# A change to a kernel

A Trainium2 kernel in raw Bass. Each change is traced through the code before it is run; then its result is given, and at the end why.

## The inputs

From the reference program:

~~~python
kernel_name = 'mk_seq_preln_d1_jaxref_r4_3ba65b'
~~~

The reference program's inputs, by name, type and shape:

~~~text
L0_attn_x: float32 [32, 512, 256]
L0_attn_Wq: float32 [256, 256]
L0_attn_bq: float32 [256]
L0_attn_Wk: float32 [256, 256]
L0_attn_bk: float32 [256]
L0_attn_Wv: float32 [256, 256]
L0_attn_bv: float32 [256]
L0_attn_Wo: float32 [256, 256]
L0_attn_bo: float32 [256]
L0_attn_W1: float32 [256, 1024]
L0_attn_b1: float32 [1024]
L0_attn_W2: float32 [1024, 256]
L0_attn_b2: float32 [256]
L0_attn_ln1_w: float32 [256]
L0_attn_ln1_b: float32 [256]
L0_attn_ln2_w: float32 [256]
L0_attn_ln2_b: float32 [256]
L0_ffn_tile_sigs: float32 [8, 32]
L0_ffn_W: float32 [8, 256, 256]
L0_ffn_b: float32 [8, 256]
~~~

## The kernel

This version passes the check below. Parts that the changes do not touch are left out, as marked.

~~~python
from contextlib import ExitStack
import math
import numpy as np
import concourse.bass as bass
from concourse import mybir
F32 = mybir.dt.float32
F32R = mybir.dt.float32r
I32 = mybir.dt.int32
U32 = mybir.dt.uint32
ALU = mybir.AluOpType
ACT = mybir.ActivationFunctionType
AX_X = mybir.AxisListType.X
P = 128
NB, L, D = 32, 512, 256
NT = L // P
KD = D // P
NH, HD = 16, 16
NPAIR = NH // 2
DFF = 1024
NM = DFF // P
NE, DPOS = 8, 32
# ... lines 22 to 25 left out
LOWEST = float(np.finfo(np.float32).min)
VW = HD + 1
MAX_AT = 6
SCORES_AT = ((0, 0), (0, 1), (0, 2), (0, 3), (1, 0))
# ... lines 30 to 43 stand in the diff
MAX_ROW = 3 * HD
def shape_constants():
    r = np.arange(P)
    parts = {}
    parts["ident"] = np.eye(P)
    q, k = r[:, None], r[None, :]
    parts["mask"] = np.concatenate([np.where(k >= q, 0.0, MASKED), np.where(k <= q, 0.0, MASKED)], 1)
    for name, stack, part in (("sel_qh", Q_STACK, "hi"), ("sel_ql", Q_STACK, "lo"),
# ... lines 52 to 59 left out
        parts[name] = m.reshape(P, -1)
    kcol = np.zeros((P, 1))
    for par in range(2):
        kcol[64 * par + MAX_ROW:64 * par + MAX_ROW + 2] = -1.0
    parts["minus_one_rows"] = kcol
# ... lines 65 to 73 stand in the diff
    div = np.exp((np.arange(0, DPOS, 2, dtype=np.float32) *
                  np.float32(-math.log(10000.0) / DPOS)).astype(np.float64)).astype(np.float32)
    ang = pos * div
    code = np.zeros((L, DPOS), np.float32)
    code[:, 0::2], code[:, 1::2] = np.sin(ang), np.cos(ang)
    codeT = np.zeros((P, L))
    codeT[:DPOS] = code.T
    parts["position_code"] = codeT
    at, cols = {}, 0
    for name, a in parts.items():
        at[name] = (cols, cols + a.shape[1])
        cols += a.shape[1]
    return np.ascontiguousarray(np.concatenate(list(parts.values()), 1).astype(np.float32)), at
def build(nc, x, Wq, bq, Wk, bk, Wv, bv, Wo, bo, W1, b1, W2, b2, ln1_w, ln1_b, ln2_w, ln2_b,
          sigs, We, be, consts, at, scratch, out):
    ctx = ExitStack()
    with ctx:
        def sb(name, shape, dt=F32):
            return ctx.enter_context(nc.sbuf_tensor(name, shape, dt))
        def sem(name):
            return ctx.enter_context(nc.semaphore(name))
        score_bank = [ctx.enter_context(nc.psum_tensor(f"score_bank{i}", [P, 512], F32)) for i in range(4)]
        ffn_bank = [ctx.enter_context(nc.psum_tensor(f"ffn_bank{i}", [P, 512], F32)) for i in range(2)]
        mix_bank = [ctx.enter_context(nc.psum_tensor(f"mix_bank{i}", [P, 512], F32)) for i in range(2)]
        input_bank = score_bank[0:2]
        select_bank = [score_bank[0:2] + ffn_bank, ffn_bank + score_bank[2:4]]
        ident = sb("ident", [P, P])
# ... lines 101 to 109 left out
        w2 = sb("w2", [P, NM, D])
# ... lines 111 to 116 left out
        x_in = sb("x_in", [P, NT, D])
# ... lines 118 to 123 left out
        nT_h = sb("nT_h", [P, KD, L], F32R)
        nT_l = sb("nT_l", [P, KD, L], F32R)
        qk_h = sb("qk_h", [P, 2, L], F32R)
        qk_l = sb("qk_l", [P, 2, L], F32R)
        q_pad = sb("q_pad", [P, NPAIR, 2, L], F32R)
        k_stack = sb("k_stack", [P, NPAIR, L], F32R)
        v_ones = sb("v_ones", [P, NT, NH * VW + HD])
        probs = sb("probs", [P, 4, 7 * 2 * P])
        ctxT = sb("ctxT", [P, 4, L])
        cn_h = sb("cn_h", [P, KD, L], F32R)
        cn_l = sb("cn_l", [P, KD, L], F32R)
# ... lines 135 to 143 left out
        mv2 = sb("mv2", [P, NT, 2])
        var1 = sb("var1", [P, 2, NT])
        scale1 = sb("scale1", [P, 2, NT])
        minus_mean1 = sb("minus_mean1", [P, NT])
# ... lines 148 to 161 stand in the diff
        wqkv_raw = staged[:, 0:KD * 3 * D].rearrange("p (k n) -> p k n", k=KD)
        wo_raw = staged[:, 1536:1536 + KD * D].rearrange("p (k n) -> p k n", k=KD)
        w1_raw = staged[:, 2048:2048 + KD * DFF].rearrange("p (k n) -> p k n", k=KD)
        route = staged[:, 4096:4096 + 1024]
        ncst = consts.shape[1]
        cst = stage2[:, 0:ncst]
        assert ncst <= NM * L
        def const(name):
            return cst[:, at[name][0]:at[name][1]]
        LEAD = 1
        loaded = sem("loaded")
        dve_step = sem("dve_step")
        pool_step = sem("pool_step")
        setup_mm = sem("setup_mm")
        setup_dve = sem("setup_dve")
        ready = sem("ready")
        PER = {}
        def counted(name, n):
            s = sem(name)
            PER[id(s)] = n
            return s
        x_loaded = counted("x_loaded", 16)
        x_used = counted("x_used", 1)
# ... lines 185 to 210 left out
        ctxq_ready = counted("ctxq_ready", NT)
# ... lines 212 to 221 left out
        n2Th_done = counted("n2Th_done", KD)
        n2Tl_done = counted("n2Tl_done", KD)
        up_ready = counted("up_ready", NM)
# ... lines 225 to 231 stand in the diff
        bn1_step = counted("bn1_step", NT)
        maxhi_step = counted("maxhi_step", 4)
# ... lines 234 to 237 left out
        sign_done = sem("sign_done")
        def until(eng, s, b, k):
            eng.wait_ge(s, b * PER[id(s)] + k)
        passed = {"DVE": sem("passed_by_dve"), "Pool": sem("passed_by_pool")}
# ... lines 242 to 254 stand in the diff
        p2_rstd = sem("p2_rstd")
# ... lines 256 to 283 stand in the diff
                                     .rearrange("p (c e) -> p c e", e=NE) for i in (0, 32, 64))
        r_small = route[:, at_small + 96:at_small + 108].rearrange("p (a c) -> p a c", c=NT)
# ... lines 286 to 293 stand in the diff
        def col(v, n):
# ... lines 295 to 302 stand in the diff
            sp.dma_start(x_in[:, :, :], x_rows[0]).then_inc(x_loaded, 16)
            sp.dma_start(cst, consts).then_inc(loaded, 16)
            sp.dma_start(wqkv_raw[:, :, 0:D], Wq.rearrange("(k p) n -> p k n", p=P)).then_inc(loaded, 16)
            sp.dma_start(wqkv_raw[:, :, D:2 * D], Wk.rearrange("(k p) n -> p k n", p=P)).then_inc(loaded, 16)
            sp.dma_start(wqkv_raw[:, :, 2 * D:], Wv.rearrange("(k p) n -> p k n", p=P)).then_inc(loaded, 16)
            sp.dma_start(wo_raw, Wo.rearrange("(k p) n -> p k n", p=P)).then_inc(loaded, 16)
            sp.dma_start(w1_raw, W1.rearrange("(k p) n -> p k n", p=P)).then_inc(loaded, 16)
            sp.dma_start(w2[:, :, :], W2.rearrange("(k p) n -> p k n", p=P)).then_inc(loaded, 16)
            sp.dma_start(qkv_bias[:, 0:2], col(bq, 2), allow_slow_non_contiguous=True).then_inc(loaded, 16)
            sp.dma_start(qkv_bias[:, 2:4], col(bk, 2), allow_slow_non_contiguous=True).then_inc(loaded, 16)
            sp.dma_start(qkv_bias[:, 4:6], col(bv, 2), allow_slow_non_contiguous=True).then_inc(loaded, 16)
            sp.dma_start(b1_col[:, :], col(b1, NM), allow_slow_non_contiguous=True).then_inc(loaded, 16)
            for i, v in enumerate((ln1_w, ln1_b, ln2_w, ln2_b)):
                sp.dma_start(ln_col[:, i, :], col(v, KD), allow_slow_non_contiguous=True).then_inc(loaded, 16)
            for row, v in ((bo_row, bo), (b2_row, b2)):
                sp.dma_start(row[:, :], v.partition_broadcast(P)).then_inc(loaded, 16)
            sp.dma_start(route[0:DPOS, 0:NE], sigs.rearrange("t p -> p t"), allow_slow_non_contiguous=True).then_inc(loaded, 16)
            sp.dma_start(ident[:, :], consts[:, at["ident"][0]:at["ident"][1]]).then_inc(loaded, 16)
            def attention(b, ahead):
                if ahead:
                    until(sp, x_used, b, 1)
                    sp.dma_start(x_in[:, :, :], x_rows[b + 1]).then_inc(x_loaded, 16)
                for half in range(2):
                    until(sp, maxT_done, b, half + 1)
                    for par in range(2):
                        for part in range(2):
                            row = 64 * par + MAX_ROW + part
                            src = 8 * par + 4 * part
                            sp.dma_start(
# ... lines 332 to 341 stand in the diff
            with sp.Fori(1, NB - 1) as b:
                attention(b, True)
                finish(b - 1)
# ... lines 345 to 355 stand in the diff
            nc.gpsimd.memset(minus_half[:, :, :], -0.5).then_inc(pool_step, 1)
            nc.gpsimd.memset(eps_col[:, :], EPS).then_inc(pool_step, 1)
            nc.gpsimd.memset(all_ones[:, :].bitcast(F32), 1.0).then_inc(pool_step, 1)
            nc.gpsimd.memset(q_pad[:, :, :, :].bitcast(F32), 0.0).then_inc(pool_step, 1)
            pool.wait_ge(pool_step, 1)
            nc.gpsimd.memset(v_ones[:, :, 0:NH * VW].rearrange("p t (h w) -> p t h w", w=VW)[:, :, :, 0:1],
# ... lines 362 to 381 left out
            def norm2(c):
# ... lines 383 to 388 left out
                for t in range(NT):
                    nc.gpsimd.tensor_scalar(normed[:, t, :], x2[:, t, :], minus_mean2[:, t:t + 1], scale2[:, t:t + 1],
                                            ALU.add, ALU.mult).then_inc(n2_ready, 1)
            def residual2(c):
                until(pool, n2_ready, c, NT)
                apart(pool, "Pool")
                nc.gpsimd.tensor_tensor(x2[:, :, :], x2[:, :, :], x_b2[:, :, :], ALU.add).then_inc(residual_ready, 1)
            def residuals(b):
# ... lines 397 to 399 left out
                for t in range(NT):
                    nc.gpsimd.tensor_tensor(x_b2[:, t, :], x_in[:, t, :], b2_row[:, :], ALU.add)
                for t in range(NT):
                    last = nc.gpsimd.tensor_scalar(x1[:, t, :], x_in[:, t, :], minus_mean1[:, t:t + 1],
                                                   scale1[:, 0, t:t + 1], ALU.add, ALU.mult)
                last.then_inc(x_used, 1)
                until(pool, x_used, b, 1)
                apart(pool, "Pool")
# ... lines 408 to 413 stand in the diff
                    apart(pool, "Pool")
                    blocks = probs[:, p % 4, 0:12 * P].rearrange("p (a h q) -> p a h q", h=2, q=P)
                    same, after = blocks[:, :, 0, :], blocks[:, :, 1, :]
                    last = probs[:, p % 4, 12 * P:14 * P].rearrange("p (a q) -> p a q", q=P)
                    for part, n, sign in ((same, 6, 1), (last, 2, 1), (after, 6, -1)):
                        done = nc.gpsimd.affine_select(
                            out=part, in_=part, compare_op=ALU.is_ge, fill=0.0,
# ... lines 421 to 429 left out
            with pool.Fori(1, NB - 1) as b:
                norm2(b - 1)
# ... lines 432 to 475 stand in the diff
            nc.scalar.activation(route[0:DPOS, 8:16], route[0:DPOS, 0:NE], ACT.Sign).then_inc(sign_done, 1)
            act.wait_ge(ready, 2)
            def round_banks(c, ready_sem, banks, dst, done_sem):
                for k in range(KD):
                    until(act, ready_sem, c, k + 1)
                    nc.scalar.activation(dst[:, k, :], banks[k][:, :], ACT.Copy).then_inc(done_sem, 1)
            def qk_hi(b, g):
                for i in range(2):
                    until(act, qk_ready, b, 2 * g + i + 1)
                    nc.scalar.activation(qk_h[:, i, :], ffn_bank[i][:, :], ACT.Identity,
                                         bias=qkv_bias[:, 2 * i + g:2 * i + g + 1]).then_inc(qkh_done, 1)
            def values(b):
                for u in range(2):
                    until(act, v_ready, b, u + 1)
                    dst = v_ones[:, 2 * u:2 * u + 2, 0:NH * VW].rearrange("p t (h w) -> p t h w", w=VW)[:, :, :, 1:VW]
                    nc.scalar.activation(dst, ffn_bank[u][:, :].rearrange("p (t h d) -> p t h d", t=2, d=HD),
                                         ACT.Copy).then_inc(v_done, 1)
            def stacks_out(b, pairs):
                for p in pairs:
# ... lines 495 to 497 left out
                    nc.scalar.activation(q_pad[64:P, p, 1, :], bank[64:P, :], ACT.Copy).then_inc(qsel_done, 1)
                    if p in ACT_K:
                        until(act, sel_ready, b, 2 * p + 2)
                        nc.scalar.activation(k_stack[:, p, :], select_bank[p // 4][(2 * p + 1) % 4][:, :], ACT.Identity,
                                             bias=minus_one_rows[:, 0:1]).then_inc(ksel_by_act, 1)
            def gelu(c, m):
                until(act, up_ready, c, m + 1)
                nc.scalar.activation(hidden[:, m, :], ffn_bank[m % 2][:, :], ACT.Gelu_apprx_tanh,
                                     bias=b1_col[:, m:m + 1]).then_inc(gelu_done, 1)
            def max_out(b, half):
# ... lines 508 to 510 left out
                nc.scalar.activation(maxT[:, :], mix_bank[half][0:16, :], ACT.Copy).then_inc(maxT_done, 1)
            def exps(b, p):
                for kc in range(NT):
                    until(act, sT_ready, b, NT * p + kc + 1)
                    if kc == 0 and p >= 4 and p % 2 == 0:
                        until(act, ctx_ready, b, p // 2 - 1)
# ... lines 517 to 527 stand in the diff
                    values(b)
# ... lines 529 to 535 stand in the diff
                if c is not None:
                    round_banks(c, n2T_ready, mix_bank, cn_h, n2Th_done)
# ... lines 538 to 549 left out
                if ahead:
                    round_banks(b + 1, nT_ready, input_bank, nT_h, nTh_done)
            round_banks(0, nT_ready, input_bank, nT_h, nTh_done)
            iteration(0, None, True)
            with act.Fori(1, NB - 1) as b:
# ... lines 555 to 582 stand in the diff
            def link(ins):
                steps[0] += 1
                ins.then_inc(dve_step, 1)
                dve.wait_ge(dve_step, steps[0])
            def stats(b):
                until(dve, x_loaded, b, 16)
                for t in range(NT):
                    nc.vector.bn_stats(stats1[:, t, :], x_in[:, t, :]).then_inc(bn1_step, 1)
# ... lines 591 to 629 left out
            nc.vector.tensor_tensor(r_onehot, r_cand, spread(r_small[:, 1, :]), ALU.is_equal).then_inc(setup_dve, 1)
# ... lines 631 to 638 left out
            for e in range(NE - 1):
                link(nc.vector.tensor_tensor(r_start[:, e + 1:e + 2], r_start[:, e:e + 1], r_groups[:, e:e + 1],
                                             ALU.add))
            link(nc.vector.memset(r_gexp, 0.0))
            for e in range(1, NE):
                link(nc.vector.scalar_tensor_tensor(r_gexp, const("unit_iota"), r_start[:, e:e + 1], r_gexp,
                                                    ALU.is_ge, ALU.add))
            nc.vector.tensor_copy(unit_expert[:, :], r_gexp)
            link(nc.vector.tensor_scalar(r_start, r_start, float(SLOTS), None, ALU.mult))
# ... lines 648 to 653 stand in the diff
            link(nc.vector.tensor_copy(r_small[:, 1, :], r_int[:, NT:2 * NT]))
            link(nc.vector.scalar_tensor_tensor(r_small[:, 2, :], r_small[:, 1, :], -float(SLOTS), r_small[:, 0, :],
                                                ALU.mult, ALU.add))
            for c in range(NT):
                nc.vector.tensor_scalar(r_row[:, c, :], const("slot_of_row"), r_small[:, 2, c:c + 1], None,
                                        ALU.is_equal)
                last = nc.vector.tensor_scalar(r_group[:, c, :], const("unit_iota"), r_small[:, 1, c:c + 1],
                                               const("position_plus_1")[:, c:c + 1], ALU.is_equal, ALU.mult)
# ... lines 662 to 673 stand in the diff
                until(dve, hi_done, c, k + 1)
                nc.vector.tensor_tensor(lo[:, k, :], banks[k][:, :], hi[:, k, :].bitcast(F32), ALU.subtract)\
                    .then_inc(lo_done, 1)
            def rest_of_banks(c, banks, hi, hi_done, lo, lo_done):
                for k in range(KD):
                    rest_of_bank(c, k, banks, hi, hi_done, lo, lo_done)
            def normalise(c):
                for t in range(NT):
                    until(dve, ctxq_ready, c, t + 1)
                    heads = score_bank[t][:, :].rearrange("p (h w) -> p h w", w=32)
                    nc.vector.reciprocal(inv_sum[:, t, :].unsqueeze(2), heads[:, :, 0:1]).then_inc(inv_step, 1)
# ... lines 685 to 706 left out
            def aggregate2(c):
# ... lines 708 to 714 left out
                nc.vector.tensor_scalar(var2[:, :], mv2[:, :, 1], EPS, None, ALU.add).then_inc(mv2_ready, 1)
            def k_stack_of(b, p):
# ... lines 717 to 719 left out
                nc.vector.tensor_scalar(k_stack[:, p, :], select_bank[p // 4][(2 * p + 1) % 4][:, :],
                                        minus_one_rows[:, 0:1], None, ALU.add).then_inc(ksel_done, 1)
            def head_max(b, h):
                until(dve, s_ready, b, h + 1)
                apart(dve, "DVE")
                for t in range(NT):
                    bank = score_bank[2 * (h % 2) + t // 2]
                    c0 = 2 * P * (t % 2)
                    lo = P if t == 0 else 0
                    block_ = bank[:, c0 + lo:c0 + 2 * P]
                    last = nc.vector.tensor_tensor_reduce(
                        out=block_, in0=block_, in1=mask[:, lo:2 * P],
                        scale=1.0, scalar=LOWEST, op0=ALU.add, op1=ALU.max, accum_out=row_max[:, t, h:h + 1])
                last.then_inc(max_done, 1)
            def max_split(b, half):
# ... lines 735 to 738 left out
                for par in range(2):
                    until(dve, maxhi_step, b, 2 * half + par + 1)
                    hi = max_hi[:, :, half, par, :].bitcast(F32)
# ... lines 742 to 745 left out
            def outputs(c, u):
                if u == 0:
                    until(dve, residual_ready, c, 1)
                    dve.wait_ge(y_free, LEAD + c)
                until(dve, down_ready, c, u + 1)
                nc.vector.tensor_tensor(y[:, 2 * u:2 * u + 2, :].rearrange("p t d -> p (t d)"),
                                        ffn_bank[u][:, :],
                                        x2[:, 2 * u:2 * u + 2, :].rearrange("p t d -> p (t d)"), ALU.add)\
                    .then_inc(y_done, 1)
# ... lines 755 to 775 stand in the diff
                    qk_lo(b, 0, 1)
                if c is not None:
                    normalise(c)
                if c is not None:
                    rest_of_banks(c, mix_bank, cn_h, cTh_done, cn_l, cTl_done)
# ... lines 781 to 788 left out
                    after_attention(c, 1)
                    aggregate2(c)
# ... lines 791 to 797 stand in the diff
                    qk_lo(b, 1, 1)
                    head_max(b, 1)
# ... lines 800 to 822 left out
                if b is not None:
                    save_ctx(b, 2)
                    if ahead:
                        rest_of_banks(b + 1, input_bank, nT_h, nTh_done, nT_l, nTl_done)
                    save_ctx(b, 3)
            rest_of_banks(0, input_bank, nT_h, nTh_done, nT_l, nTl_done)
            iteration(0, None, True)
            with dve.Fori(1, NB - 1) as b:
# ... lines 831 to 841 stand in the diff
                    dve.wait_ge(p2_bn, m * RUN + (j + 1))
                    apart(dve, "DVE")
# ... lines 844 to 866 stand in the diff
                    nc.vector.tensor_tensor(
                        rows_out[i % 2][:, 2 * u:2 * u + 2, :].rearrange("p t d -> p (t d)"),
# ... lines 869 to 890 stand in the diff
            pe.wait_ge(loaded, 16 * NLOAD)
            for m in range(6):
                for k in range(KD):
                    mm(score_bank[0][:, m:m + 1], wqkv_raw[:, k, P * m:P * m + P], ln_col[:, 1, k:k + 1],
# ... lines 895 to 922 left out
            def split_product(out, pairs):
                terms = [(a[0], a[2]) for a in pairs] + [(a[1], a[2]) for a in pairs] + [(a[0], a[3]) for a in pairs]
# ... lines 925 to 938 left out
            def context_to_rows(c):
                until(pe, ctx_saved, c, 4)
                for t in range(NT):
# ... lines 942 to 944 left out
                    last.then_inc(ctxq_ready, 1)
# ... lines 946 to 1003 left out
            def scores(b, h, c):
# ... lines 1005 to 1013 left out
                for t in range(NT):
                    bank = score_bank[2 * (h % 2) + t // 2]
                    c0 = 2 * P * (t % 2)
                    lo = P if t == 0 else 0
# ... lines 1018 to 1068 left out
            def context(b, g):
# ... lines 1070 to 1074 left out
                for kc in range(NT):
                    n = 2 * P if kc < NT - 1 else P
                    for j in range(4):
                        slot = 2 * (g % 2) + j // 2
                        r0 = 4 * P * kc + n * (j % 2)
                        last = mm(mix_bank[g % 2][32 * j:32 * j + 32, P * kc:P * kc + n],
                                  v_ones[:, kc, VW * (4 * g + j):VW * (4 * g + j) + 32],
                                  probs[:, slot, r0:r0 + n], start=kc == 0, stop=kc == NT - 1,
# ... lines 1083 to 1089 stand in the diff
                    if e >= 4:
                        pe.wait_ge(p2_weights, e - 3)
# ... lines 1092 to 1098 stand in the diff
                    project_qk(b, 0)
                if c is not None:
                    context_to_rows(c)
# ... lines 1102 to 1156 left out
            with pe.Fori(1, NB - 1) as b:
                iteration(b, b - 1, True)
            iteration(NB - 1, NB - 2, False)
# ... lines 1160 to 1188 stand in the diff
        "L0_ffn_tile_sigs", "L0_ffn_W", "L0_ffn_b"]
def kernel(**inputs):
    import concourse.bacc as bacc
# ... lines 1192 to 1194 left out
    for name in _INS:
        a = np.ascontiguousarray(inputs[name])
        arrays[f"in_{name}"] = a
        args.append(nc.dram_tensor(f"in_{name}", a.shape, mybir.dt.from_np(a.dtype), kind="ExternalInput").ap())
# ... lines 1199 to 1205 stand in the diff
    return r.results[0]["out_rows"].reshape(NB, L, D)
~~~

## The check

Each version is built for the chip and then run in the instruction-level simulator with its race detector on. The run must end, and the outputs must be finite and agree with the reference within bounds. A version can fail by a data race, a semaphore race, a deadlock, NaN or inf, wrong values, a read of memory that it has not written, or a refusal by the build. The simulator fills memory that was never written with NaN and refuses most reads of bytes that still belong to an earlier tile.

## Change 1, to the kernel above

~~~diff
--- before.py
+++ after.py
@@ -30,14 +30,13 @@
 STATS_AT = 5
 DOWN_AT = (0, 0, 1, 2, 2, 4, 6, 7)
 ACT_K = (4,)
-SLOTS = 16
-QUADS = P // SLOTS
-RUN = NB // QUADS
-assert RUN == NT
+SLOTS = 4
+RUN = 4
 DEPTH = 8
-AHEAD = 4
-NUNIT = -(-((L + NE * (SLOTS - 1)) // SLOTS) // DEPTH) * DEPTH
-NCOL = NUNIT + 2 * DEPTH
+NUNIT = -(-(-(-(L + NE * (SLOTS - 1)) // SLOTS)) // RUN)
+NCOL = (NUNIT + DEPTH) * RUN
+TAIL = NUNIT % DEPTH
+assert SLOTS * NB == P
 EMPTY = float(1 << 20)
 Q_STACK = ("hi", "lo", "hi")
 K_STACK = ("hi", "hi", "lo")
@@ -65,9 +64,8 @@
     parts["before"] = (q < k).astype(np.float32)
     parts["ones"] = np.ones((P, P))
     parts["unit_iota"] = np.broadcast_to(np.arange(NCOL), (P, NCOL))
-    parts["slot_of_row"] = np.broadcast_to(r // QUADS, (P, P))
-    parts["first_run"] = (r % QUADS - QUADS)[:, None]
-    parts["first_row"] = (L * RUN * (r % QUADS))[:, None] + L * np.arange(RUN)[None, :] - 1
+    parts["slot_of_row"] = np.broadcast_to(r // NB, (P, P))
+    parts["first_row"] = (L * (r % NB) - 1)[:, None]
     parts["position_plus_1"] = r[:, None] + P * np.arange(NT)[None, :] + 1
     parts["expert_rank"] = np.broadcast_to(NE - np.arange(NE), (P, NT, NE)).reshape(P, -1)
     pos = np.arange(L, dtype=np.float32)[:, None]
@@ -148,14 +146,14 @@
         minus_mean2 = sb("minus_mean2", [P, NT])
         var2 = sb("var2", [P, NT])
         scale2 = sb("scale2", [P, NT])
-        row_index = sb("row_index", [P, NCOL, 1 + RUN], I32)
-        gather_rows = sb("gather_rows", [P, DEPTH], I32)
+        row_index = sb("row_index", [P, NCOL], I32)
         scatter_rows = sb("scatter_rows", [P, 2, RUN], I32)
+        y_rows = sb("y_rows", [P, NT], I32)
         unit_expert = sb("unit_expert", [P, NCOL], I32)
-        unit_scale = sb("unit_scale", [P, 2, NT])
-        unit_std = sb("unit_std", [P, 2, NT])
+        unit_scale = sb("unit_scale", [P, RUN, NT])
+        unit_std = sb("unit_std", [P, RUN, NT])
         eps_col = sb("eps_col", [P, 1])
-        unit_shift = sb("unit_shift", [P, 2, NT])
+        unit_shift = sb("unit_shift", [P, RUN, NT])
         assert NH * VW + HD >= (NH - 1) * VW + 32
         staged = probs[:, :, :].rearrange("p a b -> p (a b)")
         stage2 = hidden[:, :, :].rearrange("p a b -> p (a b)")
@@ -225,7 +223,8 @@
         gelu_done = counted("gelu_done", NM)
         down_ready = counted("down_ready", 2)
         y_done = counted("y_done", 2)
-        y_stored = counted("y_stored", 16)
+        y_stored = counted("y_stored", 16 * NT)
+        y_rows_step = counted("y_rows_step", 1)
         y_free = sem("y_free")
         inv_step = counted("inv_step", NT)
         bn2_step = counted("bn2_step", NT)
@@ -242,13 +241,14 @@
         def apart(eng, name):
             eng.sem_inc(passed[name], 1)
         p2_zeroed = sem("p2_zeroed")
+        slots_zeroed = counted("slots_zeroed", 16)
         p2_raw = sem("p2_raw")
+        p2_bias_raw = sem("p2_bias_raw")
         p2_tr = sem("p2_tr")
-        p2_hi = sem("p2_hi")
         p2_bias = sem("p2_bias")
+        p2_bias_ready = sem("p2_bias_ready")
         p2_weights = sem("p2_weights")
-        p2_gather_rows = sem("p2_gather_rows")
-        p2_gather = [sem(f"p2_gather{i}") for i in range(DEPTH)]
+        p2_load = [sem(f"p2_load{i}") for i in range(DEPTH)]
         p2_bn = sem("p2_bn")
         p2_mv = sem("p2_mv")
         p2_std = sem("p2_std")
@@ -256,28 +256,39 @@
         p2_scale = sem("p2_scale")
         p2_norm = sem("p2_norm")
         p2_nT = sem("p2_nT")
-        p2_nTh = sem("p2_nTh")
-        p2_nTl = sem("p2_nTl")
+        p2_copied = sem("p2_copied")
         p2_y = sem("p2_y")
         p2_scatter_rows = sem("p2_scatter_rows")
         p2_out = sem("p2_out")
+        P2_LEAD = 4
         p2_scatter = [sem(f"p2_scatter{i}") for i in range(2)]
         HL = NE * KD * D
-        we_raw = staged[:, 0:HL].rearrange("p (e o d) -> p e o d", e=NE, o=KD)
-        pads = q_pad[:, :, :, :].rearrange("p a b c -> p (a b c)")
-        we_h = pads[:, 0:HL].rearrange("p (e k o) -> p e k o", e=NE, k=KD)
-        we_l = pads[:, HL:2 * HL].rearrange("p (e k o) -> p e k o", e=NE, k=KD)
+        def pair_of_experts(v):
+            return v.rearrange("p (e o d) -> p e o d", e=2, o=KD)
+        we_raw = [pair_of_experts(v) for v in (
+            v_ones[:, :, :].rearrange("p a b -> p (a b)")[:, 0:2 * KD * D],
+            staged[:, HL + NE * D:HL + NE * D + 2 * KD * D],
+            x_in[:, :, :].rearrange("p t d -> p (t d)"),
+            ctxT[:, :, :].rearrange("p a b -> p (a b)")[:, 0:2 * KD * D])]
+        we_T = staged[:, 0:HL]
+        we_of = we_T.rearrange("p (e k o) -> p e k o", e=NE, k=KD)
         bias_parts = k_stack[:, :, :].rearrange("p a b -> p (a b)")[:, 0:NE * D]
         bias_of = bias_parts.rearrange("p (e o) -> p e o", e=NE)
         bias_raw = staged[:, HL:HL + NE * D]
         BIAS_LO = 32
         all_ones = sb("all_ones", [P, P], F32R)
-        rows_in = [(stage2, staged)[i // AHEAD][:, RUN * D * (i % AHEAD):RUN * D * (i % AHEAD + 1)]
-                   .rearrange("p (j d) -> p j d", j=RUN) for i in range(DEPTH)]
+        unit_cols = RUN * D
+        spare = ctxT[:, :, :].rearrange("p a b -> p (a b)")
+        rows_in = [v.rearrange("p (j d) -> p j d", j=RUN) for v in
+                   [stage2[:, unit_cols * i:unit_cols * (i + 1)] for i in range(4)] +
+                   [spare[:, 0:unit_cols], spare[:, unit_cols:2 * unit_cols],
+                    x_in[:, :, :].rearrange("p t d -> p (t d)"), staged[:, HL + NE * D:HL + NE * D + unit_cols]]]
+        assert len(rows_in) == DEPTH
         rows_out = [y, x2]
         unit_normed = [normed, x1]
         p2_banks = [ffn_bank, score_bank[0:2]]
-        p2_T = [(nT_h, nT_l), (cn_h, cn_l)]
+        p2_T = [w2[:, 4 * i:4 * i + 4, :].rearrange("p m d -> p (m d)").rearrange("p (k c) -> p k c", k=KD)
+                for i in range(2)]
         b_wide = route[:, 16:16 + KD * P].rearrange("p (k n) -> p k n", k=KD)
         at_small = 16 + KD * P
         r_score, r_cand, r_onehot = (route[:, at_small + i:at_small + i + NT * NE]
@@ -286,8 +297,8 @@
         r_groups = route[:, at_small + 108:at_small + 116]
         r_start = route[:, at_small + 116:at_small + 124]
         r_gexp = route[:, at_small + 124:at_small + 124 + NCOL]
-        r_tmp = route[:, at_small + 272:at_small + 272 + NCOL]
-        assert NCOL <= 128
+        r_tmp = route[:, at_small + 300:at_small + 300 + NCOL]
+        assert 124 + NCOL <= 300 and at_small + 300 + NCOL <= 1024
         r_int = sb("r_int", [P, 8], I32)
         r_row = staged[:, 5120:5120 + NT * P].rearrange("p (c n) -> p c n", c=NT)
         r_group = staged[:, 5632:5632 + NT * NCOL].rearrange("p (c n) -> p c n", c=NT)
@@ -295,8 +306,10 @@
             return v.rearrange("(m p) -> p m", p=P)
         NLOAD = 19
         x_rows = x.rearrange("b (t p) d -> b p t d", p=P)
-        y_rows = scratch.rearrange("(t p) (b d) -> b p t d", t=NT, b=NB)
-        scratch_runs = scratch.rearrange("l (q r) -> (l q) r", q=QUADS)
+        scratch_rows = scratch.rearrange("a (b d) -> (a b) d", b=NB)
+        batch_slots = scratch.rearrange("a (b d) -> b a d", b=NB)
+        zero_row = consts[DPOS:DPOS + 1, at["position_code"][0]:at["position_code"][0] + D]
+        unit_rows = scratch.rearrange("(m j a) (b d) -> m (a b) j d", j=RUN, a=SLOTS, b=NB)
         block = ctx.enter_context(nc.Block())
         @block.sync
         def _(sp):
@@ -332,10 +345,10 @@
                                 q_pad[row:row + 1, 4 * half:4 * half + 4, par, :].bitcast(F32),
                                 maxT[src:src + 4, :],
                             ).then_inc(max_rows[half], 16)
+                nslots = NUNIT * RUN * SLOTS
+                sp.dma_start(batch_slots[b, 0:nslots], zero_row.broadcast_to([nslots, D])).then_inc(slots_zeroed, 16)
             def finish(c):
-                until(sp, y_done, c, 2)
-                sp.dma_start(y_rows[c], y[:, :, :]).then_inc(y_stored, 16)
-                until(sp, y_stored, c, 16)
+                until(sp, y_stored, c, 16 * NT)
                 sp.sem_inc(y_free, 1)
             sp.sem_inc(y_free, LEAD)
             attention(0, True)
@@ -345,11 +358,30 @@
             attention(NB - 1, False)
             finish(NB - 2)
             until(sp, ctx_ready, NB - 1, 4)
-            sp.dma_start(staged[:, 0:HL].rearrange("p (e o d) -> p e o d", e=NE, o=KD),
-                         We.rearrange("e (o p) d -> p e o d", p=P)).then_inc(p2_raw, 16)
+            until(sp, x_used, NB - 1, 1)
+            for i in range(3):
+                sp.dma_start(we_raw[i], We[2 * i:2 * i + 2].rearrange("e (o p) d -> p e o d", p=P))\
+                    .then_inc(p2_raw, 16)
             for part in (0, BIAS_LO):
-                sp.dma_start(bias_raw[part:part + 1, :], be.rearrange("(a e) o -> a (e o)", a=1)).then_inc(p2_raw, 16)
+                sp.dma_start(bias_raw[part:part + 1, :], be.rearrange("(a e) o -> a (e o)", a=1))\
+                    .then_inc(p2_bias_raw, 16)
+            until(sp, ctxq_ready, NB - 1, NT)
+            sp.dma_start(we_raw[3], We[6:8].rearrange("e (o p) d -> p e o d", p=P)).then_inc(p2_raw, 16)
             finish(NB - 1)
+            sp.wait_ge(p2_tr, NE)
+            def load_unit(m, i):
+                sp.dma_start(rows_in[i], unit_rows[m]).then_inc(p2_load[i], 16)
+            for m in range(DEPTH):
+                load_unit(m, m)
+            with sp.Fori(DEPTH, NUNIT - TAIL, DEPTH) as n0:
+                for i in range(DEPTH):
+                    sp.wait_ge(p2_out, 2 * n0 + (2 * (i - DEPTH) + P2_LEAD + 2))
+                    load_unit(n0 + i, i)
+            for i in range(TAIL):
+                sp.wait_ge(p2_out, 2 * (NUNIT - TAIL + i - DEPTH) + P2_LEAD + 2)
+                load_unit(NUNIT - TAIL + i, i)
+            for i in range(DEPTH):
+                sp.wait_ge(p2_load[i], 16 * (NUNIT // DEPTH + (1 if i < TAIL else 0)))
         @block.gpsimd
         def _(pool):
             nc.gpsimd.memset(v_ones[:, :, :], 0.0).then_inc(pool_step, 1)
@@ -408,6 +440,21 @@
                 for t in range(NT):
                     last = nc.gpsimd.tensor_tensor(x1[:, t, :], x1[:, t, :], bo_row[:, :], ALU.add)
                 last.then_inc(x1_ready, 1)
+            def next_rows(c):
+                pool.wait_ge(y_free, LEAD + c)
+                apart(pool, "Pool")
+                nc.gpsimd.tensor_scalar(y_rows[:, :], y_rows[:, :], 1.0, None, ALU.add).then_inc(y_rows_step, 1)
+            def store(c):
+                until(pool, y_rows_step, c, 1)
+                apart(pool, "Pool")
+                until(pool, y_done, c, 2)
+                apart(pool, "Pool")
+                until(pool, slots_zeroed, c, 16)
+                apart(pool, "Pool")
+                for t in range(NT):
+                    nc.gpsimd.indirect_dma_start(
+                        scratch_rows, bass.IndirectOffsetOnAxis(ap=y_rows[:, t:t + 1].bitcast(U32), axis=0),
+                        y[:, t, :], None, bounds_check=NUNIT * RUN * SLOTS * NB - 1, oob_is_err=False).then_inc(y_stored, 16)
             def masks(b):
                 for p in range(NPAIR):
                     until(pool, exp_done, b, NT * (p + 1))
@@ -432,44 +479,37 @@
                 residual2(b - 1)
                 residuals(b)
                 norm1(b + 1)
+                next_rows(b - 1)
                 masks(b)
+                store(b - 1)
             norm2(NB - 2)
             residual2(NB - 2)
             residuals(NB - 1)
+            next_rows(NB - 2)
             masks(NB - 1)
+            store(NB - 2)
             nc.gpsimd.memset(bias_parts.bitcast(F32), 0.0).then_inc(p2_zeroed, 1)
             norm2(NB - 1)
             residual2(NB - 1)
-            def gather(m, i):
-                pool.wait_ge(p2_gather_rows, m + 1)
-                apart(pool, "Pool")
-                nc.gpsimd.indirect_dma_start(
-                    rows_in[i].rearrange("p j d -> p (j d)"), None, scratch_runs,
-                    bass.IndirectOffsetOnAxis(ap=gather_rows[:, i:i + 1].bitcast(U32), axis=0),
-                    bounds_check=L * QUADS - 1, oob_is_err=False).then_inc(p2_gather[i], 16)
+            next_rows(NB - 1)
+            store(NB - 1)
             def scatter(n, i):
                 pool.wait_ge(p2_scatter_rows, n + 1)
                 apart(pool, "Pool")
-                pool.wait_ge(p2_out, 2 * n + 2)
+                pool.wait_ge(p2_out, 2 * n + (P2_LEAD + 2))
                 apart(pool, "Pool")
                 for j in range(RUN):
                     nc.gpsimd.indirect_dma_start(
                         out, bass.IndirectOffsetOnAxis(ap=scatter_rows[:, i % 2, j:j + 1].bitcast(U32), axis=0),
                         rows_out[i % 2][:, j, :], None,
                         bounds_check=NB * L - 1, oob_is_err=False).then_inc(p2_scatter[i % 2], 16)
-            until(pool, y_stored, NB - 1, 16)
-            for m in range(AHEAD):
-                gather(m, m)
-            pool.wait_ge(p2_tr, NE)
-            apart(pool, "Pool")
-            with pool.Fori(0, NUNIT, DEPTH) as n0:
+            with pool.Fori(0, NUNIT - TAIL, DEPTH) as n0:
                 for i in range(DEPTH):
-                    gather(n0 + (i + AHEAD), (i + AHEAD) % DEPTH)
                     scatter(n0 + i, i)
+            for i in range(TAIL):
+                scatter(NUNIT - TAIL + i, i)
             for i in range(2):
                 pool.wait_ge(p2_scatter[i], 16 * RUN * (NUNIT // 2))
-            for i in range(DEPTH):
-                pool.wait_ge(p2_gather[i], 16 * (NUNIT // DEPTH + (1 if i < AHEAD else 0)))
         @block.scalar
         def _(act):
             act.wait_ge(loaded, 16 * NLOAD)
@@ -517,11 +557,11 @@
                     n = 4 * P if kc < NT - 1 else 2 * P
                     nc.scalar.activation(probs[:, p % 4, 4 * P * kc:4 * P * kc + n], score_bank[kc][:, 0:n],
                                          ACT.Exp, scale=SCALE).then_inc(exp_done, 1)
-            def weights_hi():
+            def weights_out():
                 for i in range(NE):
                     act.wait_ge(p2_tr, i + 1)
-                    dst = we_h.rearrange("p e k o -> p (e k o)")[:, 512 * i:512 * i + 512]
-                    nc.scalar.activation(dst, score_bank[i % 4][:, :], ACT.Copy).then_inc(p2_hi, 1)
+                    nc.scalar.activation(we_T[:, KD * D * i:KD * D * i + KD * D], score_bank[i % 4][:, :], ACT.Copy)\
+                        .then_inc(p2_weights, 1)
             def iteration(b, c, ahead):
                 if b is not None:
                     qk_hi(b, 0)
@@ -529,7 +569,7 @@
                 if c is not None:
                     round_banks(c, cT_ready, mix_bank, cn_h, cTh_done)
                 if b is None:
-                    weights_hi()
+                    weights_out()
                 if b is not None:
                     stacks_out(b, range(0, 4))
                     qk_hi(b, 1)
@@ -555,28 +595,42 @@
                 iteration(b, b - 1, True)
             iteration(NB - 1, NB - 2, False)
             iteration(None, NB - 1, False)
+            def unit_sqrt(m, i):
+                act.wait_ge(p2_mv, m + 1)
+                nc.scalar.activation(unit_std[:, i % RUN, :], mv2[:, :, 1], ACT.Sqrt, bias=eps_col[:, :])\
+                    .then_inc(p2_std, 1)
             def unit_norm(m, i):
-                act.wait_ge(p2_mv, m + 1)
-                nc.scalar.activation(unit_std[:, i % 2, :], mv2[:, :, 1], ACT.Sqrt, bias=eps_col[:, :])\
-                    .then_inc(p2_std, 1)
                 act.wait_ge(p2_scale, m + 1)
                 if not (isinstance(m, int) and m < 2):
                     act.wait_ge(p2_nT, (m - 1) * KD)
                 for j in range(RUN):
                     last = nc.scalar.activation(unit_normed[i % 2][:, j, :], rows_in[i % DEPTH][:, j, :], ACT.Identity,
-                                                bias=unit_shift[:, i % 2, j:j + 1], scale=unit_scale[:, i % 2, j:j + 1])
+                                                bias=unit_shift[:, i % RUN, j:j + 1],
+                                                scale=unit_scale[:, i % RUN, j:j + 1])
                 last.then_inc(p2_norm, 1)
-            def unit_hi(m, i):
+            def unit_copy(m, i):
                 for k in range(KD):
                     act.wait_ge(p2_nT, m * KD + (k + 1))
-                    nc.scalar.activation(p2_T[i % 2][0][:, k, :], mix_bank[k][:, :], ACT.Copy).then_inc(p2_nTh, 1)
+                    nc.scalar.activation(p2_T[i % 2][:, k, :], mix_bank[k][:, :], ACT.Copy)\
+                        .then_inc(p2_copied, 1)
+            def unit_act(n, i, left):
+                if left > 1:
+                    unit_copy(n + 1, i + 1)
+                if left > 3:
+                    unit_sqrt(n + 3, i + 3)
+                if left > 2:
+                    unit_norm(n + 2, i + 2)
+            unit_sqrt(0, 0)
+            unit_sqrt(1, 1)
             unit_norm(0, 0)
+            unit_sqrt(2, 2)
             unit_norm(1, 1)
-            unit_hi(0, 0)
-            with act.Fori(0, NUNIT, DEPTH) as n0:
+            unit_copy(0, 0)
+            with act.Fori(0, NUNIT - TAIL - DEPTH, DEPTH) as n0:
                 for i in range(DEPTH):
-                    unit_hi(n0 + (i + 1), i + 1)
-                    unit_norm(n0 + (i + 2), i + 2)
+                    unit_act(n0 + i, i, DEPTH)
+            for n in range(NUNIT - TAIL - DEPTH, NUNIT):
+                unit_act(n, n % DEPTH, NUNIT - n)
         @block.vector
         def _(dve):
             steps = [0]
@@ -648,6 +702,7 @@
             link(nc.vector.tensor_tensor(r_score, r_score, r_start.unsqueeze(1).broadcast_to([P, NT, NE]), ALU.add))
             link(nc.vector.tensor_tensor(r_score, r_score, r_onehot, ALU.mult))
             link(nc.vector.tensor_reduce(r_small[:, 0, :], r_score, AX_X, ALU.add))
+            nc.vector.tensor_scalar(y_rows[:, :], r_small[:, 0, :], float(NB), -1.0, ALU.mult, ALU.add)
             link(nc.vector.tensor_copy(r_int[:, 0:NT], r_small[:, 0, :]))
             link(nc.vector.tensor_scalar(r_int[:, NT:2 * NT], r_int[:, 0:NT], SLOTS.bit_length() - 1, None,
                                          ALU.arith_shift_right))
@@ -662,12 +717,8 @@
             last.then_inc(setup_dve, 1)
             dve.wait_ge(setup_mm, 4)
             nc.vector.tensor_scalar(r_gexp, score_bank[2][:, 0:NCOL], 0.0, EMPTY, ALU.is_equal, ALU.mult)
-            link(nc.vector.tensor_scalar(r_tmp, score_bank[2][:, 0:NCOL], float(QUADS), const("first_run"),
-                                         ALU.mult, ALU.add))
-            link(nc.vector.tensor_tensor(row_index[:, :, 0], r_gexp, r_tmp, ALU.add))
-            for j in range(RUN):
-                link(nc.vector.scalar_tensor_tensor(row_index[:, :, 1 + j], score_bank[2][:, 0:NCOL],
-                                                    const("first_row")[:, j:j + 1], r_gexp, ALU.add, ALU.add))
+            link(nc.vector.tensor_scalar(r_tmp, score_bank[2][:, 0:NCOL], const("first_row"), None, ALU.add))
+            link(nc.vector.tensor_tensor(row_index[:, :], r_gexp, r_tmp, ALU.add))
             nc.vector.memset(max_parts[:, :, :, :, :, :], 0.0).then_inc(ready, 1)
             dve.wait_ge(ready, 2)
             def rest_of_bank(c, k, banks, hi, hi_done, lo, lo_done):
@@ -755,21 +806,15 @@
             def save_ctx(b, g):
                 until(dve, ctx_ready, b, g + 1)
                 nc.vector.tensor_copy(ctxT[:, g, :], mix_bank[g % 2][:, :]).then_inc(ctx_saved, 1)
-            def weights_lo():
-                dve.wait_ge(p2_raw, 48)
+            def bias_rows():
+                dve.wait_ge(p2_bias_raw, 32)
                 dve.wait_ge(p2_zeroed, 1)
                 for part in (0, BIAS_LO):
                     nc.vector.tensor_copy(bias_parts[part:part + 1, :], bias_raw[part:part + 1, :]).then_inc(p2_bias, 1)
                 dve.wait_ge(p2_bias, 2)
                 lo_row = slice(BIAS_LO, BIAS_LO + 1)
                 nc.vector.tensor_tensor(bias_parts[lo_row, :], bias_raw[lo_row, :], bias_parts[lo_row, :].bitcast(F32),
-                                        ALU.subtract)
-                for i in range(NE):
-                    dve.wait_ge(p2_hi, i + 1)
-                    part = slice(KD * D * i, KD * D * i + KD * D)
-                    nc.vector.tensor_tensor(we_l.rearrange("p e k o -> p (e k o)")[:, part], score_bank[i % 4][:, :],
-                                            we_h.rearrange("p e k o -> p (e k o)")[:, part].bitcast(F32),
-                                            ALU.subtract).then_inc(p2_weights, 1)
+                                        ALU.subtract).then_inc(p2_bias_ready, 1)
             def iteration(b, c, ahead):
                 if b is not None:
                     qk_lo(b, 0, 0)
@@ -791,7 +836,7 @@
                 if b is not None:
                     k_stack_of(b, 3)
                 else:
-                    weights_lo()
+                    bias_rows()
                 if b is not None:
                     head_max(b, 0)
                     qk_lo(b, 1, 0)
@@ -831,11 +876,8 @@
                 iteration(b, b - 1, True)
             iteration(NB - 1, NB - 2, False)
             iteration(None, NB - 1, False)
-            def gather_table(m, i):
-                nc.vector.tensor_copy(gather_rows[:, i % DEPTH:i % DEPTH + 1], row_index[:, bass.ds(m, 1), 0])\
-                    .then_inc(p2_gather_rows, 1)
             def row_stats(m, i, n0):
-                dve.wait_ge(p2_gather[i % DEPTH], n0 * (16 // DEPTH) + 16 * (i // DEPTH + 1))
+                dve.wait_ge(p2_load[i % DEPTH], n0 * (16 // DEPTH) + 16 * (i // DEPTH + 1))
                 for j in range(RUN):
                     nc.vector.bn_stats(stats2[:, j, :], rows_in[i % DEPTH][:, j, :]).then_inc(p2_bn, 1)
                 for j in range(RUN):
@@ -844,23 +886,18 @@
                     last = nc.vector.bn_aggr(mv2[:, j, :], stats2[:, j, :])
                 last.then_inc(p2_mv, 1)
             def scale_shift(m, i):
-                if not (isinstance(m, int) and m < 2):
-                    dve.wait_ge(p2_norm, m - 1)
+                if not (isinstance(m, int) and m < RUN):
+                    dve.wait_ge(p2_norm, m - (RUN - 1))
                 dve.wait_ge(p2_std, m + 1)
-                scale, shift = unit_scale[:, i % 2, :], unit_shift[:, i % 2, :]
-                nc.vector.reciprocal(scale, unit_std[:, i % 2, :]).then_inc(p2_rstd, 1)
+                scale, shift = unit_scale[:, i % RUN, :], unit_shift[:, i % RUN, :]
+                nc.vector.reciprocal(scale, unit_std[:, i % RUN, :]).then_inc(p2_rstd, 1)
                 dve.wait_ge(p2_rstd, m + 1)
                 nc.vector.scalar_tensor_tensor(shift, mv2[:, :, 0], -1.0, scale, ALU.mult, ALU.mult)\
                     .then_inc(p2_scale, 1)
-            def unit_lo(m, i):
-                for k in range(KD):
-                    dve.wait_ge(p2_nTh, m * KD + (k + 1))
-                    nc.vector.tensor_tensor(p2_T[i % 2][1][:, k, :], mix_bank[k][:, :],
-                                            p2_T[i % 2][0][:, k, :].bitcast(F32), ALU.subtract).then_inc(p2_nTl, 1)
             def unit_out(n, i, n0):
                 if not (isinstance(n, int) and n < 2):
                     dve.wait_ge(p2_scatter[i % 2], n0 * (16 * RUN // 2) + 16 * RUN * (i // 2))
-                nc.vector.tensor_copy(scatter_rows[:, i % 2, :], row_index[:, bass.ds(n, 1), 1:1 + RUN])\
+                nc.vector.tensor_copy(scatter_rows[:, i % 2, :], row_index[:, bass.ds(n * RUN, RUN)])\
                     .then_inc(p2_scatter_rows, 1)
                 for u in range(2):
                     dve.wait_ge(p2_y, 2 * n + (u + 1))
@@ -869,22 +906,22 @@
                         p2_banks[i % 2][u][:, :],
                         rows_in[i % DEPTH][:, 2 * u:2 * u + 2, :].rearrange("p t d -> p (t d)"), ALU.add)\
                         .then_inc(p2_out, 1)
-            def units(n0):
-                for i in range(DEPTH):
-                    gather_table(n0 + (i + AHEAD), i + AHEAD)
-                    row_stats(n0 + (i + 2), i + 2, n0)
-                    unit_lo(n0 + (i + 1), i + 1)
-                    scale_shift(n0 + (i + 2), i + 2)
+            def units(n0, left):
+                for i in range(min(DEPTH, left)):
+                    if left - i > 3:
+                        row_stats(n0 + (i + 3), i + 3, n0)
                     unit_out(n0 + i, i, n0)
-            for m in range(AHEAD):
-                gather_table(m, m)
-            for m in range(2):
+                    if left - i > 3:
+                        scale_shift(n0 + (i + 3), i + 3)
+            dve.sem_inc(p2_out, P2_LEAD)
+            for m in range(3):
                 row_stats(m, m, 0)
                 scale_shift(m, m)
-            unit_lo(0, 0)
-            units(0)
-            with dve.Fori(DEPTH, NUNIT, DEPTH) as n0:
-                units(n0)
+            units(0, NUNIT)
+            with dve.Fori(DEPTH, NUNIT - TAIL - DEPTH, DEPTH) as n0:
+                units(n0, NUNIT)
+            units(NUNIT - TAIL - DEPTH, TAIL + DEPTH)
+            units(NUNIT - TAIL, TAIL)
         @block.tensor
         def _(pe):
             mm = nc.tensor.matmul
@@ -1083,7 +1120,7 @@
                                   skip_group_check=True)
                 last.then_inc(ctx_ready, 1)
             def weights():
-                pe.wait_ge(p2_raw, 48)
+                pe.wait_ge(p2_raw, 16 * 4)
                 for e in range(NE):
                     if e == 2:
                         until(pe, x2_done, NB - 1, 2)
@@ -1092,7 +1129,7 @@
                     for k in range(KD):
                         for o in range(KD):
                             last = nc.tensor.transpose(score_bank[e % 4][:, D * k + P * o:D * k + P * o + P],
-                                                       we_raw[:, e, o, P * k:P * k + P], ident[:, :])
+                                                       we_raw[e // 2][:, e % 2, o, P * k:P * k + P], ident[:, :])
                     last.then_inc(p2_tr, 1)
             def iteration(b, c, ahead):
                 if b is not None:
@@ -1160,29 +1197,34 @@
             iteration(None, NB - 1, False)
             def unit_transposes(m, i):
                 if not (isinstance(m, int) and m == 0):
-                    pe.wait_ge(p2_nTl, m * KD)
+                    pe.wait_ge(p2_copied, m * KD)
                 pe.wait_ge(p2_norm, m + 1)
                 transpose_rows(unit_normed[i % 2], mix_bank, p2_nT)
             def unit_products(n, i):
-                pe.wait_ge(p2_nTl, n * KD + KD)
-                hi, lo = p2_T[i % 2]
-                e = pe.value_load(unit_expert[0:1, bass.ds(n, 1)], min_val=0, max_val=NE - 1)
+                pe.wait_ge(p2_copied, n * KD + KD)
+                pe.wait_ge(p2_out, 2 * n + (P2_LEAD - 2))
+                nT = p2_T[i % 2]
                 for j in range(RUN):
+                    e = pe.value_load(unit_expert[0:1, bass.ds(n * RUN + j, 1)], min_val=0, max_val=NE - 1)
                     dst = p2_banks[i % 2][j // 2][:, D * (j % 2):D * (j % 2) + D]
-                    c = slice(P * j, P * j + P)
-                    terms = [(a[:, k, c], w[:, bass.ds(e, 1), k, :]) for a, w in ((hi, we_h), (lo, we_h), (hi, we_l))
-                             for k in range(KD)]
-                    terms.append((all_ones[:, :], bias_of[:, bass.ds(e, 1), :]))
-                    for t, (lhsT, rhs) in enumerate(terms):
-                        last = mm(dst, lhsT, rhs, start=t == 0, stop=t == len(terms) - 1)
+                    mm(dst, all_ones[:, :], bias_of[:, bass.ds(e, 1), :], start=True, stop=False)
+                    for k in range(KD):
+                        last = mm(dst, nT[:, k, P * j:P * j + P], we_of[:, bass.ds(e, 1), k, :],
+                                  start=False, stop=k == KD - 1)
                     if j % 2:
                         last.then_inc(p2_y, 1)
             pe.wait_ge(p2_weights, NE)
+            pe.wait_ge(p2_bias_ready, 1)
             unit_transposes(0, 0)
-            with pe.Fori(0, NUNIT, DEPTH) as n0:
+            with pe.Fori(0, NUNIT - TAIL, DEPTH) as n0:
                 for i in range(DEPTH):
                     unit_transposes(n0 + (i + 1), i + 1)
                     unit_products(n0 + i, i)
+            for i in range(TAIL):
+                n = NUNIT - TAIL + i
+                if n + 1 < NUNIT:
+                    unit_transposes(n + 1, i + 1)
+                unit_products(n, i)
 _INS = ["L0_attn_x", "L0_attn_Wq", "L0_attn_bq", "L0_attn_Wk", "L0_attn_bk", "L0_attn_Wv", "L0_attn_bv",
         "L0_attn_Wo", "L0_attn_bo", "L0_attn_W1", "L0_attn_b1", "L0_attn_W2", "L0_attn_b2",
         "L0_attn_ln1_w", "L0_attn_ln1_b", "L0_attn_ln2_w", "L0_attn_ln2_b",
@@ -1199,7 +1241,7 @@
     consts, at = shape_constants()
     arrays["shape_constants"] = consts
     cst = nc.dram_tensor("shape_constants", consts.shape, F32, kind="ExternalInput").ap()
-    scratch = nc.dram_tensor("attended", (L, NB * D), F32, kind="Internal").ap()
+    scratch = nc.dram_tensor("attended", (NCOL * SLOTS, NB * D), F32, kind="Internal").ap()
     out = nc.dram_tensor("out_rows", (NB * L, D), F32, kind="ExternalOutput").ap()
     build(nc, *args, cst, at, scratch, out)
     r = run_bass_kernel_spmd(nc, [arrays], core_ids=[0])
~~~

### Trace

1. Hunks in order.
- Constants: SLOTS 4, RUN 4. NUNIT = ceil(ceil(536/4)/4) = ceil(134/4) = 34; NCOL = 42·4 = 168; TAIL = 2.
- Constants table: `slot_of_row`, `first_row` rebuilt, `first_run` dropped.
- SBUF: `row_index` [P,168], `gather_rows` gone, `y_rows` new, `unit_*` four deep.
- Semaphores: `y_stored` 64 per batch; new `y_rows_step`, `slots_zeroed`, `p2_bias_raw`, `p2_bias_ready`, `p2_load[8]`, `p2_copied`; `p2_out` starts at P2_LEAD = 4.
- Views: raw weights in v_ones, staged, x_in and ctxT; eight `rows_in`; `p2_T` in w2; scratch views.
- SP: zeroes batch slots in `attention`, splits weight loads, loads units.
- Pool: `next_rows`, `store`; gathers removed.
- ACT: `weights_out`, `unit_sqrt`, `unit_copy`. DVE: `y_rows`, index table, `bias_rows`, `units`. PE: fp32 expert products with one expert per column.
- Scratch becomes (672, 8192).

2. Space and table bounds. SBUF changes are -448 (`row_index`), -32, +16, +448 (`unit_expert`), +96: net +80 bytes. `r_gexp` ends at 124+168 = 292, under 300; `r_tmp` ends at 272+468 = 740, under 1024; `r_group` ends at 5632+672 = 6304, under 7168. `ncst` includes parts left out, so its sum cannot be formed.

3. Do the row indices agree? Slot s sits in column s//4, partition (s%4)·32+b. `unit_rows` has (a b) on partitions, with steps 32·D and D, which merge. `y_rows` starts at 32·s-1 and gains 1 before batch 0, giving 32·s+b in `scratch_rows`. Output row is `L*(r%NB)-1` plus position+1. They agree. An empty column entry adds 2^20, past the 16383 bound.

4. Is all scratch that units read written? Units 0 to 33 cover 34·16 = 544 rows; `nslots` is 34·4·4 = 544. The zero source is row 32 of `position_code`, zero since only rows 0 to 31 are filled. Covered.

5. Overlays. `we_raw[1]` is staged[6144:7168], clear of we_T (0:4096) and bias_raw (4096:6144). v_ones and staged are filled after `until(sp, ctx_ready, NB - 1, 4)`, x_in after x_used, ctxT after ctxq_ready. Row slots 4, 6 and 7 overwrite raw weights only after `sp.wait_ge(p2_tr, NE)`. Slots 0 to 3 are hidden, freed through `finish(NB - 1)`, which follows y_done and so the down products. w2 is overwritten after `p2_nT`, from PE transposes behind those products; the Trainium skill's tensor-engine page states that matmuls complete in program order.

6. Unit counts. `p2_out` after unit n is 4+2(n+1) = 2n+6. `scatter(n)` waits 2n+6. Loading unit 8 waits 2·8+(2·(-8)+6) = 6, unit 0 done. Unit 33 waits 2·25+6 = 56, unit 25 done. PE unit n waits 2n+2, unit n-2 done, so its PSUM pair is free. Row stats for unit 33 use slot 1 and wait 24·2+16·2 = 80, five loads (1, 9, 17, 25, 33). Final scatter wait is 16·4·17, matching 17 units per parity. These close.

7. Can the unit pipeline deadlock? DVE issues row_stats(3), out(0), scale_shift(3). ACT issues copy(1), sqrt(3), norm(2). PE issues transposes(1), products(0), transposes(2), products(1). out(0) needs copy(0), which precedes the loop; scale_shift(3) needs sqrt(3), fed by row_stats(3) earlier. Trip n=30: left is 4, sqrt(33) runs; n=31 norms 33; n=32 copies 33. No cycle. mv2 is rewritten only after scale_shift waited p2_std. p2_T[m%2] is rewritten after transposes(m), which follow products(m-2) on PE.

8. Can the batch loop deadlock? DVE outputs(b-1) and Pool next_rows(b-1) need finish(b-2), which needs store(b-2) after masks(b-1). SP issues attention(b-1), including the x load, before finish(b-2). No cycle on the printed lines. y_rows is rewritten only after `pool.wait_ge(y_free, LEAD + c)`, so store(c-1) has read its offsets.

9. Weights. PE waits 16·4 on `p2_raw` for four loads; both bias loads use `p2_bias_raw` with a wait of 32. All are totals, so completion order does not matter. fp32 operands sit beside an F32R bias matmul in one sequential accumulation group; each instruction has a matching pair.

10. Is `slots_zeroed` met only by the intended DMA? SP issues `sp.dma_start(batch_slots[b, 0:nslots], ...).then_inc(slots_zeroed, 16)` each batch. The sole wait is Pool's `until(pool, slots_zeroed, c, 16)`, value 16(c+1), after masks(c+1). For c=1 the value is 32. SP issues zero(1) in attention(1), then waits finish(0), which proves zero(0) only. attention(2) waits x_used(2) and maxT_done(2), and issues zero(2). Pool reaches store(1) after masks(2), needing scores whose maxima passed through maxT_done(2).

11. So finish(0) does not keep zero(1) and zero(2) from both being outstanding while Pool waits for 32. If both are outstanding, the count is 16 from zero(0) plus any mix of both DMAs' increments. Does sharing the SP queue order them? The Trainium skill's DMA page says completion is not FIFO per issuing engine, and that two DMAs in flight on one semaphore can satisfy a wait before the earlier one lands; it asks for one semaphore per in-flight slot. The other DMA semaphores respect that: p2_load has eight, and y_stored, p2_raw and p2_scatter wait for a total before reuse. No printed wait of SP on `slots_zeroed` closes this one. If the wait passes early, a late zero of batch 1 can overwrite a stored row.

12. Weighing. Unit counts, overlays and addresses close. The one open place is the `slots_zeroed` wait. In practice zero(c) has about one batch's time to finish, so values would likely be right; the exposure is to the race detector. The forecast is a semaphore race, with a pass possible if the detector takes one queue's DMA increments as ordered.

Verdict before the run: it fails with a semaphore race (chance of passing: 40 in 100).

### Result

The version failed with a semaphore race.

~~~text
SemaphoreRace: Pool (I-565) waits for semaphore $167 slots_zeroed >= 496, which can be met by SP (I-119) (incremented it to 496) and also by SP (I-140) (incremented it to 512): on hardware the wait may pass after either.
~~~

## Trying a fix

Steps 10 and 11 found this: Pool's wait for 496 is `store(NB - 2)`, batch 30's zeroing makes 496 and batch 31's makes 512, with no order between them. SP must see each zeroing complete before issuing the next, which orders every later increment after the counted ones.

~~~diff
--- before.py
+++ after.py
@@ -347,4 +347,6 @@
                             ).then_inc(max_rows[half], 16)
                 nslots = NUNIT * RUN * SLOTS
+                if not (isinstance(b, int) and b == 0):
+                    until(sp, slots_zeroed, b - 1, 16)
                 sp.dma_start(batch_slots[b, 0:nslots], zero_row.broadcast_to([nslots, D])).then_inc(slots_zeroed, 16)
             def finish(c):
~~~

Before zeroing batch b, SP waits for 16·b, the full count of all earlier zeroings, so at most one is in flight and 512 is ordered after 496. The new wait depends only on a DMA already issued, so it adds no cycle; batch 0 skips it. No space or total changes. The remaining risk is a second fault in the unit pipeline or in left-out lines that this message hid; a pass is more likely. Chance of passing: 76 in 100.

The patched version passed the check.

The pass confirms that making SP wait for each zeroing before it issues the next settles the semaphore, and that no second fault stood behind it in the simulator; the patched version was not run on a chip. The patch cures the fault and keeps the whole change. It gives up the overlap of two zeroings. Two semaphores taken by batch parity, with the loop unrolled by two, would be another cure, since `finish(b)` already holds the zeroing of batch b+2 behind the wait in `store(b)`; it was not run.

## Why change 1 failed

The rule is in the Trainium skill's DMA page: two DMAs in flight on one semaphore can fill a wait before the earlier one has landed. By that page a chip is exposed too: late zeros of a batch could overwrite rows already scattered by `store(c)`. That harm is not run.

Before the change there was no zeroing and no `slots_zeroed`: each batch's rows were written by one plain DMA, and SP waited for it before the next.

The trace in hindsight. Steps 10 and 11 decided it, and they hold for the last two zeroings. The trace worked the case c=1; the message reports the last batches, where the two increments come from separate instructions. The result settles the doubt in step 12 about whether one queue's DMA increments count as ordered: here they do not. The patched version's pass supports the closures of steps 4 to 9 in the simulator only. It does not show why no earlier c was reported. Step 2 left the `ncst` sum open because parts are left out; the version built.

To carry over. When a change adds a per-iteration DMA that increments one shared semaphore, check that the issuer cannot start the next DMA before the current one has landed or the consumer has passed its wait for it. Sharing a queue does not provide that order.
